# A change to a kernel

A Trainium2 kernel in raw Bass. Each change is traced through the code before it is run; then its result is given, and at the end why.

## The inputs

From the reference program:

~~~python
kernel_name = 'mk_cond_seq_d2_seqx_r8_66cf1c'
~~~

The reference program's inputs, by name, type and shape:

~~~text
x: float32 [32, 128, 128]
cond_256: float32 [32, 32]
fside_BxS_0: float32 [32, 128]
L0_cond_norm_w: float32 [128, 32]
L0_cond_up_w: float32 [1024, 128]
L0_cond_down_w: float32 [128, 512]
L1_cond_W_t1: float32 [128, 32]
L1_cond_b_t1: float32 [128]
L1_cond_W_t2: float32 [128, 128]
L1_cond_b_t2: float32 [128]
L1_cond_W_c: float32 [768, 128]
L1_cond_b_c: float32 [768]
L1_cond_W_qkv: float32 [384, 128]
L1_cond_b_qkv: float32 [384]
L1_cond_W_o: float32 [128, 128]
L1_cond_b_o: float32 [128]
L1_cond_W_f1: float32 [512, 128]
L1_cond_b_f1: float32 [512]
L1_cond_W_f2: float32 [128, 512]
L1_cond_b_f2: float32 [128]
~~~

## The kernel

This version passes the check below. Parts that the changes do not touch are left out, as marked.

~~~python
from contextlib import ExitStack
import numpy as np
import concourse.bass as bass
from concourse import mybir
F32 = mybir.dt.float32
BF16 = mybir.dt.bfloat16
ALU = mybir.AluOpType
ACT = mybir.ActivationFunctionType
X_AXIS = mybir.AxisListType.X
P = 128
B = 32
D = 128
C = 32
FF = 512
FC = FF // P
NH = 16
DH = D // NH
GRP = 4
GT = GRP * P
NG = B // GRP
NQ = 4
HQ = NH // NQ
VW = 32
# ... lines 24 to 28 left out
ROUND = 1.5 * 2.0 ** 23
# ... lines 30 to 34 left out
    at, out = 0, {}
# ... lines 36 to 42 left out
class Count:
    def __init__(self, eng, i, width):
        self.eng, self.i, self.width, self.kept = eng, i, width, {}
        self.static = isinstance(i, int)
    def at(self, c, times=1, plus=0, now=False):
        by, add = self.width * times, c * times + plus
        if self.static:
            return by * self.i + add
        if (by, add) not in self.kept:
            self.kept[by, add] = self.eng.snap(self.i * by + add)
            if now:
                self.eng.to_reg(self.kept[by, add])
        return self.kept[by, add]
    def per(self, width):
        other = Count(self.eng, self.i, width)
        other.kept = self.kept
        return other
    def live(self, c, total):
        return not self.static or 0 <= self.width * self.i + c < total
# ... lines 62 to 68 left out
def build(nc, x, first, early, late, cond, out):
    x_d = x.rearrange("b t d -> t b d")
    out_d = out.rearrange("b t d -> t b d")
    with ExitStack() as ctx:
        def sb(name, shape, dt=F32):
            return ctx.enter_context(nc.sbuf_tensor(name, shape, dt))
        def sem(name):
            return ctx.enter_context(nc.semaphore(name))
        def sems(name, n):
            return [sem(f"{name}{k}") for k in range(n)]
        x_tok = sb("x_tok", [P, B * D])
# ... lines 80 to 89 left out
        def wl(name):
            a, b = LATE_AT[name]
            return w_late[:, a:b]
        eye = wf("eye")
        eye_b = sb("eye_b", [P, P], BF16)
        ones = sb("ones", [P, P])
        scale0 = sb("scale0", [D, B])
# ... lines 97 to 99 left out
        mods = sb("mods", [D, 6, B])
# ... lines 101 to 107 left out
        ssq = sb("ssq", [P, B])
        ms = sb("ms", [P, B])
# ... lines 110 to 115 stand in the diff
        hid = sb("hid", [P, 2, FF])
        amax = sb("amax", [P, 4])
        qstep = sb("qstep", [P, 4])
        qscale = sb("qscale", [P, 4])
        ystep = sb("ystep", [P, 4])
        hrnd = sb("hrnd", [P, 2, FF])
        hint = sb("hint", [P, 2, FF], BF16)
        hintT = sb("hintT", [P, 2, FC, P], BF16)
        stats = sb("stats", [P, GRP, 6])
        mv = sb("mv", [P, GRP, 2])
        var_e = sb("var_e", [P, GRP])
        rstd = sb("rstd", [P, GRP])
        neg_mean = sb("neg_mean", [P, GRP])
        shift = sb("shift", [P, GRP])
        xn_tile = sb("xn_tile", [P, 2, D])
        xc = sb("xc", [P, GRP, D])
        xn = sb("xn", [P, GRP, D])
        h1T = sb("h1T", [D, GRP, P])
        q_f = sb("q_f", [D, GT])
        k_f = sb("k_f", [D, GT])
        q_rest = sb("q_rest", [D, GT])
        k_rest = sb("k_rest", [D, GT])
        q_part = sb("q_part", [D, 3, GT], BF16)
        k_part = sb("k_part", [D, 3, GT], BF16)
# ... lines 140 to 150 left out
        oT = sb("oT", [D, B * P])
        projT = sb("projT", [D, GRP, P])
        g_act = sb("g_act", [P, FC, GT])
# ... lines 154 to 156 left out
        def bank(n):
            return psum[:, n, :]
        x_loaded = sems("x_loaded", NG // 2)
        first_loaded, early_loaded, late_loaded, cond_loaded = sem("first_loaded"), sem("early_loaded"), sem("late_loaded"), sem("cond_loaded")
        const_set, half_set, eye_b_set, k_const_set, v_const_set = (
            sem(n) for n in ("const_set", "half_set", "eye_b_set", "k_const_set", "v_const_set"))
        scale0_mm, scale0_set, t1_mm, t1_set, t2_mm, t2_set, c_set, mods_mm, mods_set = (
            sem(n) for n in ("scale0_mm", "scale0_set", "t1_mm", "t1_set", "t2_mm", "t2_set", "c_set", "mods_mm", "mods_set"))
        wabs_set, wabs_mm, wstep_set, winv_set, wrnd_set, wint_set, wtern_set, wternT_mm, wternT_set = (
            sem(n) for n in ("wabs_set", "wabs_mm", "wstep_set", "winv_set", "wrnd_set", "wint_set", "wtern_set", "wternT_mm", "wternT_set"))
# ... lines 167 to 174 stand in the diff
            sem("b_" + n) for n in ("m1", "mrest", "m2", "m", "mT_mm", "mT", "m_stacked", "oraw", "o4", "oinv", "otok", "oT_mm", "oT"))
        c_proj_mm, c_proj, c_res_mm, c_x2, c_stats, c_mv, c_var, c_rstd, c_xc, c_xn, c_xT, c_h2T, c_f2_mm, c_yT, c_y_mm, c_out, stored = (
            sem("c_" + n) for n in ("proj_mm", "proj", "res_mm", "x2", "stats", "mv", "var", "rstd", "xc", "xn", "xT", "h2T", "f2_mm", "yT", "y_mm", "out", "stored"))
        c_f1_mm, c_gelu = sems("c_f1_mm", FC), sems("c_gelu", FC)
        block = ctx.enter_context(nc.Block())
        def mm(o, w, m, start=True, stop=True):
            return nc.tensor.matmul(o, w, m, start=start, stop=stop)
        def tile_cols(t, off, n=1):
            return t[:, off:off + n * D] if isinstance(off, int) else t[:, bass.ds(off, n * D)]
        def col(t, c):
            return t[:, c:c + 1] if isinstance(c, int) else t[:, bass.ds(c, 1)]
        @block.sync
        def _(sp):
# ... lines 188 to 197 left out
            def attention(t):
                two = t.per(2)
                for j in range(8):
# ... lines 201 to 210 left out
                    if j % 4 == 3:
                        send_max()
                        if stacks:
                            ready, exps_done = two.at(g + 1, now=True), t.at(b + 1, now=True)
# ... lines 215 to 249 left out
        def _(pe):
# ... lines 251 to 262 left out
            def transpose_down():
                pe.wait_ge(wtern_set, 1)
                pe.wait_ge(eye_b_set, 1)
                for f in range(FC):
                    last = nc.tensor.transpose(bank(5).bitcast(BF16)[:, f * P:(f + 1) * P], w_tern[:, f * P:(f + 1) * P], eye_b[:, :])
                last.then_inc(wternT_mm, 1)
            def modulations():
# ... lines 270 to 272 left out
                for n in range(6):
                    last = mm(bank(7)[:, n * B:(n + 1) * B], wl("cw")[:, n * D:(n + 1) * D], c_act[:, :])
                last.then_inc(mods_mm, 1)
            def gated_mlp(t):
                for j in range(4):
# ... lines 278 to 281 left out
                    if t.static and t.i == 1 and j == 2:
                        modulations()
                    if t.static and t.i == 2 and j == 3:
                        pe.wait_ge(mods_set, 6)
                    if t.static and t.i == 0 and j == 2:
                        pe.wait_ge(early_loaded, 16)
                    if t.live(j - 1, B):
                        pe.wait_ge(a_xn, t.at(j))
                        if t.live(j - 2, B):
                            pe.wait_ge(a_h0T, t.at(j - 1))
                        nc.tensor.transpose(bank(0)[:, 0:P], xn0[:, (j - 1) % 2, :], eye).then_inc(a_xT, 1)
                    if t.live(j - 2, B):
                        n = j % 2
                        pe.wait_ge(a_h0T, t.at(j - 1))
# ... lines 296 to 306 stand in the diff
                            pe.wait_ge(wternT_set, 1)
                        pe.wait_ge(a_hint, t.at(j - 3))
                        if t.live(j - 5, B):
                            pe.wait_ge(a_hintT, t.at(j - 4))
                        for f in range(FC):
                            last = nc.tensor.transpose(bank(5).bitcast(BF16)[:, f * P:(f + 1) * P],
                                                       hint[:, n, f * P:(f + 1) * P], eye_b[:, :])
                        last.then_inc(a_hintT_mm, 1)
                    if t.live(j - 2, B):
# ... lines 316 to 318 left out
                        mm(bank(3 + n), h0T[:, n, :], we("up")[:, 0:FF]).then_inc(a_val_mm, 1)
                    if t.live(j - 5, B):
                        n = (j - 5) % 2
                        pe.wait_ge(a_hintT, t.at(j - 4))
                        if t.live(j - 6, B):
                            pe.wait_ge(a_x1, t.at(j - 5))
# ... lines 325 to 330 stand in the diff
                        mm(bank(1), wl("wq"), h1T[:, :, :]).then_inc(g_q_mm, 1)
                        mm(bank(2), wl("wk"), h1T[:, :, :]).then_inc(g_k_mm, 1)
            passes(pe, 4, 3, 8, 11, gated_mlp)
            pe.wait_ge(a_h1T, B)
            pe.wait_ge(g_k, 1)
            def scores(c, q, sem_, k_rows, base):
                qs, ks, t0 = q_st[c // 4], k_st[c // 4], (c % 4) * P
                for h in range(HQ):
                    qh, kh = qs[0:k_rows, q * HQ + h, t0:t0 + P], ks[0:k_rows, q * HQ + h, t0:t0 + P]
# ... lines 340 to 345 stand in the diff
                    b, pb = j - 8, j - 6
                    on, pre = t.live(b, B), t.live(pb, B)
                    g = j // 4
                    first_group = t.static and t.i == 0 and g == 0
                    def exp_pass(q):
                        if not on:
                            return
                        if q == 0:
                            pe.wait_ge(m_stacked, t.at(b + 1, 16))
                        if q >= 2:
                            pe.wait_ge(b_exp[q - 2], t.at(b + 1))
                        if q == 1 and t.live(b - 2, B):
                            pe.wait_ge(b_oT, t.at(b - 1))
                        scores(b % 8, q, b_s2[q], K_EXP, 2)
# ... lines 360 to 370 left out
                    def weigh(q):
# ... lines 372 to 376 left out
                        for r in range(HQ):
                            last = mm(bank(4)[VW * r:VW * (r + 1), q * P:(q + 1) * P],
                                      v_aug[:, g % 2, b % 4, q * HQ + r, :], probs[:, q, r, :])
                        last.then_inc(b_av[q], 1)
                    def to_tokens(c):
                        pe.wait_ge(b_oraw, t.at(c + 1))
                        for s in range(NQ):
                            last = nc.tensor.transpose(bank(5)[:, s * P:(s + 1) * P], o_raw[:, s, :], eye)
                        last.then_inc(b_o4, 1)
                    def to_features(c):
                        pe.wait_ge(b_otok, t.at(c + 1))
                        nc.tensor.transpose(bank(7)[:, 0:P], o_tok[:, :, :, :].rearrange("p a b c -> p (a b c)"), eye).then_inc(b_oT_mm, 1)
# ... lines 389 to 394 left out
                        if t.live(b + 1, B):
                            pe.wait_ge(b_m, t.at(b + 2))
# ... lines 397 to 411 stand in the diff
                        weigh(0)
                        max_pass(0)
                        max_pass(1)
                        exp_pass(3)
# ... lines 416 to 424 left out
                    else:
                        exp_pass(1)
# ... lines 427 to 430 left out
                        if t.live(b - 1, B):
                            to_tokens(b - 1)
                        if j % 4 == 3:
                            wait_for_max()
                            exp_pass(2)
                            transpose_max()
# ... lines 437 to 442 stand in the diff
                            pe.wait_ge(g_k, two.at(g))
                            for s in range(GRP):
                                last = mm(bank(6)[:, s * D:(s + 1) * D], h1T[:, s, :], wl("wv"))
                            last.then_inc(g_v_mm, 1)
                        weigh(0)
                        max_pass(2)
                        exp_pass(3)
# ... lines 450 to 457 left out
                    if t.static and t.i == B // 8 and j == 7:
# ... lines 459 to 464 stand in the diff
                def up(f):
                    if t.live(-2, NG):
                        if f == 0:
                            pe.wait_ge(c_h2T, t.at(-1))
                        if f >= 2:
                            pe.wait_ge(c_gelu[f - 2], t.at(-1))
                        elif t.live(-3, NG):
# ... lines 472 to 497 stand in the diff
                        pe.wait_ge(c_out, t.at(-3))
                    for s in range(GRP):
                        last = nc.tensor.transpose(bank(6)[:, s * P:(s + 1) * P], yT[:, s, :], eye)
                    last.then_inc(c_y_mm, 1)
                if t.live(-2, NG):
                    if t.live(-3, NG):
                        pe.wait_ge(c_yT, t.at(-2))
                    for f in range(FC):
                        pe.wait_ge(c_gelu[f], t.at(-1))
                        last = mm(bank(5), wl("f2")[:, f * D:(f + 1) * D], g_act[:, f, :], f == 0, f == FC - 1)
                    last.then_inc(c_f2_mm, 1)
            passes(pe, 1, 4, 8, NG + 3, mlp)
        @block.scalar
        def _(act):
# ... lines 512 to 515 left out
            nc.scalar.activation(t1[:, :], bank(1)[:, 0:B], ACT.Silu, bias=wf("b_t1")).then_inc(t1_set, 1)
            act.wait_ge(t2_set, 1)
            nc.scalar.activation(c_act[:, :], t2[:, :], ACT.Silu).then_inc(c_set, 1)
            def squares(tiles):
                for b in tiles:
                    if b % (2 * GRP) in (0, GRP):
                        act.wait_ge(x_loaded[b // (2 * GRP)], 16)
                    nc.scalar.activation(tile_cols(oT, b * D), tile_cols(x_tok, b * D), ACT.Square,
                                         accum_out=col(ssq, b)).then_inc(ssq_act, 1)
# ... lines 525 to 542 stand in the diff
                            act.wait_ge(g_shift, t.per(1).at(-1))
                        if t.live(j - 13, B):
# ... lines 545 to 557 stand in the diff
                                             bias=col(mods[:, 1, :], t.at(j - 12)), scale=col(mods[:, 0, :], t.at(j - 12))).then_inc(a_h1T, 1)
                    if t.static and t.i < 2:
                        b = 2 * GRP + 3 * (4 * t.i + j)
                        squares(range(b, b + 3))
                    if t.static and t.i == 2 and j == 3:
                        act.wait_ge(mods_set, 6)
                    if t.static and t.i == 8 and j == 2:
                        act.wait_ge(late_loaded, 16)
                        act.wait_ge(g_q_mm, 1)
                        nc.scalar.activation(q_f[:, :], bank(1), ACT.Identity, bias=wl("b_q")).then_inc(g_q, 1)
                        act.wait_ge(g_k_mm, 1)
# ... lines 569 to 574 stand in the diff
                    b = j - 8
                    on = t.live(b, B)
# ... lines 577 to 580 left out
                    def save_features(c):
                        act.wait_ge(b_oT_mm, t.at(c + 1))
                        nc.scalar.activation(tile_cols(oT, t.at(c, P)), bank(7)[:, 0:P], ACT.Identity,
                                             bias=wl("b_v")).then_inc(b_oT, 1)
                    def exps(q):
                        act.wait_ge(b_s2[q], t.at(b + 1))
                        nc.scalar.activation(probs[:, q, :, :].rearrange("p a b -> p (a b)"), bank(2 + q % 2), ACT.Exp,
                                             scale=DH ** -0.5).then_inc(b_exp[q], 1)
# ... lines 589 to 607 left out
                    if j % 4 == 0 and two.live(g - 1, NG):
                        act.wait_ge(g_v_mm, two.at(g))
                        if t.static and t.i == 0:
                            act.wait_ge(v_const_set, 2)
                        nc.scalar.copy(v_aug[:, (g - 1) % 2, :, :, 0:DH].rearrange("p s h d -> p (s h) d"),
                                       bank(6).rearrange("p (sh d) -> p sh d", d=DH)).then_inc(g_v, 1)
# ... lines 614 to 617 left out
                    if j % 4 == 2 and two.live(g, NG) and not first_group:
                        act.wait_ge(g_q_mm, two.at(g + 1))
                        if two.live(g - 1, NG):
                            act.wait_ge(g_q_split, two.at(g))
                        nc.scalar.activation(q_f[:, :], bank(6), ACT.Identity, bias=wl("b_q")).then_inc(g_q, 1)
                    if t.static and t.i == B // 8 and j == 7:
# ... lines 624 to 629 stand in the diff
                        act.wait_ge(c_f1_mm[f], t.at(-1))
                        if f == 0 and t.live(-3, NG):
                            act.wait_ge(c_f2_mm, t.at(-2))
                        nc.scalar.activation(g_act[:, f, :], bank(2 + f % 2), ACT.Gelu_apprx_tanh,
                                             bias=wl("b_f1")[:, f:f + 1]).then_inc(c_gelu[f], 1)
            passes(act, 1, 4, 8, NG + 3, mlp)
        @block.vector
        def _(dve):
# ... lines 638 to 640 left out
            v.memset(round_c[:, :], ROUND).then_inc(half_set, 1)
            v.memset(zero_c[:, :], 0.0).then_inc(half_set, 1)
# ... lines 643 to 680 left out
            def gated_mlp(t):
                for j in range(4):
# ... lines 683 to 685 left out
                    if t.static and t.i == 1 and j == 3:
                        dve.wait_ge(mods_mm, 1)
                        dve.wait_ge(late_loaded, 16)
                        for n in range(6):
                            v.tensor_scalar(mods[:, n, :], bank(7)[:, n * B:(n + 1) * B], wl("b_c")[:, n:n + 1], None, ALU.add).then_inc(mods_set, 1)
# ... lines 691 to 697 left out
                    elif t.live(j - 6, B):
                        dve.wait_ge(a_x1, t.at(j - 5))
# ... lines 700 to 711 stand in the diff
                        m = (j - 5) % 4
                        xs = tile_cols(x_tok, t.at(j - 5, D))
# ... lines 714 to 737 stand in the diff
                    if t.static and t.i == 2 and j == 0:
                        dve.wait_ge(ssq_act, 7 * GRP)
                        mean_squares(5 * GRP, 8 * GRP)
# ... lines 741 to 747 stand in the diff
                    b, pb = j - 8, j - 6
                    on, pre = t.live(b, B), t.live(pb, B)
                    g = j // 4
                    def maxima(q):
                        if pre:
                            dve.wait_ge(b_s[q], t.at(pb + 1))
                            v.tensor_reduce(mx[:, pb % 2, q * HQ:(q + 1) * HQ], bank(q % 2).rearrange("p (h k) -> p h k", h=HQ),
                                            X_AXIS, ALU.max).then_inc(b_max[q], 1)
# ... lines 756 to 772 left out
                    if pre:
                        m, parts = mx[:, pb % 2, :], m_part[:, pb % 2, :, :]
                        dve.wait_ge(b_max[3], t.at(pb + 1))
                        v.tensor_scalar(parts[:, 0, :], m, -1.0, None, ALU.mult).then_inc(b_m1, 1)
                        dve.wait_ge(b_m1, t.at(pb + 1))
                        v.scalar_tensor_tensor(m_rest[:, :], m, -1.0, parts[:, 0, :], ALU.mult, ALU.subtract).then_inc(b_mrest, 1)
# ... lines 779 to 781 left out
                        v.tensor_tensor(parts[:, 2, :], m_rest[:, :], parts[:, 1, :], ALU.subtract).then_inc(b_m, 1)
                    if two.live(g, NG) and not (t.static and t.i == 0 and g == 0):
                        if j % 4 == 2:
                            first_part(g_q, q_f, q_part, g_q_split, q_stacked, g_q0, two, g)
                        if j % 4 == 3:
# ... lines 787 to 820 stand in the diff
                        dve.wait_ge(stored, t.at(-3, 16))
                    v.tensor_tensor(out_t[:, :, :].rearrange("p a b -> p (a b)"), bank(6),
                                    tile_cols(x_tok, t.at(-3, GT), GRP), ALU.add).then_inc(c_out, 1)
                if t.live(-2, NG):
                    dve.wait_ge(c_f2_mm, t.at(-1))
                    for s in range(GRP):
                        last = v.tensor_scalar(yT[:, s, :], bank(5)[:, s * P:(s + 1) * P], bf2,
                                               col(mods[:, 5, :], t.at(-2, GRP, s)), ALU.add, ALU.mult)
                    last.then_inc(c_yT, 1)
            passes(dve, 1, 4, 8, NG + 3, mlp)
        @block.gpsimd
        def _(pool):
# ... lines 833 to 836 left out
            pool.wait_ge(half_set, 4)
            def rms(g, ms_ready):
# ... lines 839 to 852 stand in the diff
                                zero_c[:, :].to_broadcast([P, GT]), ALU.add).then_inc(g_h1T, 1)
# ... lines 854 to 872 stand in the diff
                        if t.live(j - 5, B):
                            pool.wait_ge(a_hintT_mm, t.at(j - 4))
# ... lines 875 to 883 stand in the diff
                    if t.static:
                        for g, ms_ready in {(0, 1): [(1, 2)], (1, 1): [(2, 3)], (1, 2): [(3, 3)], (1, 3): [(4, 3)],
# ... lines 886 to 888 left out
                            pool.wait_ge(rstd0_set, NG)
                    if t.static and t.i == 8 and j == 0:
# ... lines 891 to 897 stand in the diff
                p.tensor_tensor(xc[:, :, :], tile_cols(x_tok, off, GRP).rearrange("p (s d) -> p s d", s=GRP),
                                mv[:, :, 0].unsqueeze(2).to_broadcast([P, GRP, D]), ALU.subtract).then_inc(xc_set, 1)
                pool.wait_ge(var_set, n)
                p.tensor_tensor(rstd[:, :], var_e[:, :], half[:, 0:GRP], ALU.pow).then_inc(rstd_set, 1)
                pool.wait_ge(rstd_set, n)
                pool.wait_ge(xc_set, n)
                p.tensor_tensor(xn[:, :, :], xc[:, :, :], rstd[:, :].unsqueeze(2).to_broadcast([P, GRP, D]), ALU.mult).then_inc(xn_set, 1)
            def attention(t):
                two = t.per(2)
                for j in range(8):
                    g = j // 4
                    if two.live(g, NG) and not (t.static and t.i == 0 and g == 0):
# ... lines 910 to 946 left out
~~~

## The check

Each version is built for the chip and then run in the instruction-level simulator with its race detector on. The run must end, and the outputs must be finite and agree with the reference within bounds. A version can fail by a data race, a semaphore race, a deadlock, NaN or inf, wrong values, a read of memory that it has not written, or a refusal by the build. The simulator fills memory that was never written with NaN and refuses most reads of bytes that still belong to an earlier tile.

## Change 1, to the kernel above

~~~diff
--- before.py
+++ after.py
@@ -110,6 +110,7 @@
         half = sb("half", [P, B])
         rstd0 = sb("rstd0", [P, B])
         round_c, zero_c, eps_c = sb("round_c", [P, 1]), sb("zero_c", [P, 1]), sb("eps_c", [P, 1])
+        warm = sb("warm", [P, 1])
         xn0 = sb("xn0", [P, 2, D])
         h0T = sb("h0T", [D, 2, P])
         gate = sb("gate", [P, 2, FF])
@@ -167,8 +168,8 @@
         ssq_act, ssq_dve, ms_set, rstd0_set = sem("ssq_act"), sem("ssq_dve"), sem("ms_set"), sem("rstd0_set")
         a_xn, a_xT, a_h0T, a_gate_mm, a_val_mm, a_gate, a_hid, a_amax, a_qstep, a_qscale, a_ystep, a_hrnd, a_hint, a_hintT_mm, a_hintT, a_y_mm, a_x1, a_stats, a_mv, a_ln, a_lnT, a_h1T = (
             sem("a_" + n) for n in ("xn", "xT", "h0T", "gate_mm", "val_mm", "gate", "hid", "amax", "qstep", "qscale", "ystep", "hrnd", "hint", "hintT_mm", "hintT", "y_mm", "x1", "stats", "mv", "ln", "lnT", "h1T"))
-        g_var, g_mean, g_rstd, g_shift, g_h1T, g_q_mm, g_k_mm, g_v_mm, g_q, g_k, g_q0, g_k0, g_v, g_split = (
-            sem("g_" + n) for n in ("var", "mean", "rstd", "shift", "h1T", "q_mm", "k_mm", "v_mm", "q", "k", "q0", "k0", "v", "split"))
+        g_var, g_mean, g_rstd, g_shift, g_h1T, g_q_mm, g_k_mm, g_v_mm, g_q, g_k, g_q0, g_k0, g_v, g_q_rest, g_k_rest = (
+            sem("g_" + n) for n in ("var", "mean", "rstd", "shift", "h1T", "q_mm", "k_mm", "v_mm", "q", "k", "q0", "k0", "v", "q_rest", "k_rest"))
         g_q_split, g_k_split, q_stacked, k_stacked = sem("g_q_split"), sem("g_k_split"), sem("q_stacked"), sem("k_stacked")
         b_s, b_max, b_s2, b_exp, b_av = (sems("b_" + n, NQ) for n in ("s", "max", "s2", "exp", "av"))
         b_m1, b_mrest, b_m2, b_m, b_mT_mm, b_mT, m_stacked, b_oraw, b_o4, b_oinv, b_otok, b_oT_mm, b_oT = (
@@ -296,11 +297,6 @@
                         if t.live(j - 4, B):
                             pe.wait_ge(a_gate, t.at(j - 3))
                         mm(bank(1 + n), h0T[:, n, :], we("up")[:, FF:2 * FF]).then_inc(a_gate_mm, 1)
-                    if t.live(j - 12, B):
-                        pe.wait_ge(a_ln, t.at(j - 11))
-                        if t.live(j - 13, B):
-                            pe.wait_ge(a_h1T, t.at(j - 12))
-                        nc.tensor.transpose(bank(7)[:, 0:P], xn_tile[:, j % 2, :], eye).then_inc(a_lnT, 1)
                     if t.live(j - 4, B):
                         n = j % 2
                         if t.static and t.i == 1 and j == 0:
@@ -325,6 +321,11 @@
                         for f in range(FC):
                             last = mm(bank(6)[:, 0:D], hintT[:, n, f, :], w_ternT[:, f, :], f == 0, f == FC - 1)
                         last.then_inc(a_y_mm, 1)
+                    if t.live(j - 12, B):
+                        pe.wait_ge(a_ln, t.at(j - 11))
+                        if t.live(j - 13, B):
+                            pe.wait_ge(a_h1T, t.at(j - 12))
+                        nc.tensor.transpose(bank(7)[:, 0:P], xn_tile[:, j % 2, :], eye).then_inc(a_lnT, 1)
                     if t.static and t.i == 8 and j == 2:
                         pe.wait_ge(g_h1T, 1)
                         pe.wait_ge(a_gate, B)
@@ -340,6 +341,18 @@
                     w, m = (qh, kh) if k_rows == K_MAX else (kh, qh)
                     last = mm(bank(base + q % 2)[:, h * P:(h + 1) * P], w, m)
                 last.then_inc(sem_, 1)
+            def output_projection(t, to):
+                mm(bank(to), wl("wo"), tile_cols(oT, t.at(0, GT), GRP)).then_inc(c_proj_mm, 1)
+            def residual(t, to):
+                pe.wait_ge(c_proj, t.at(1))
+                for s in range(GRP):
+                    last = nc.tensor.transpose(bank(to)[:, s * P:(s + 1) * P], projT[:, s, :], eye)
+                last.then_inc(c_res_mm, 1)
+            def normalized_features(t, to):
+                pe.wait_ge(c_xn, t.at(1))
+                for s in range(GRP):
+                    last = nc.tensor.transpose(bank(to)[:, s * P:(s + 1) * P], xn[:, s, :], eye)
+                last.then_inc(c_xT, 1)
             def attention(t):
                 two = t.per(2)
                 for j in range(8):
@@ -397,15 +410,17 @@
                     def project(weights, ready, done):
                         pe.wait_ge(ready, two.at(g + 1))
                         mm(bank(6), wl(weights), h1T[:, :, :]).then_inc(done, 1)
-                    exp_pass(0)
-                    if j % 4 == 2:
-                        exp_pass(1)
-                        if t.live(b - 1, B):
-                            to_tokens(b - 1)
+                    def project_q():
                         if two.live(g, NG) and not first_group:
                             if two.live(g - 1, NG):
                                 pe.wait_ge(g_v, two.at(g))
                             project("wq", g_h1T, g_q_mm)
+                    exp_pass(0)
+                    if j % 4 == 2 and not (t.static and t.i == 0):
+                        exp_pass(1)
+                        if t.live(b - 1, B):
+                            to_tokens(b - 1)
+                        project_q()
                         wait_for_max()
                         exp_pass(2)
                         transpose_max()
@@ -437,6 +452,8 @@
                         else:
                             transpose_max()
                             exp_pass(2)
+                        if j % 4 == 2:
+                            project_q()
                         if j % 4 == 3 and two.live(g, NG) and not first_group:
                             project("wk", g_q, g_k_mm)
                         if j % 4 == 0 and two.live(g - 1, NG):
@@ -459,6 +476,18 @@
                         to_tokens(b)
                         pe.wait_ge(b_oT, t.at(b))
                         to_features(b)
+                    if t.static and t.i == B // 8:
+                        if j == 5:
+                            pe.wait_ge(g_v, NG)
+                            output_projection(Count(pe, 0, 1), 6)
+                        if j == 6:
+                            residual(Count(pe, 0, 1), 6)
+                            pe.wait_ge(b_max[3], B)
+                            output_projection(Count(pe, 1, 1), 0)
+                        if j == 7:
+                            pe.wait_ge(c_x2, 1)
+                            normalized_features(Count(pe, 0, 1), 6)
+                            residual(Count(pe, 1, 1), 1)
             passes(pe, 8, 2, 4, 5, attention)
             pe.wait_ge(b_oT, B)
             def mlp(t):
@@ -472,26 +501,19 @@
                             pe.wait_ge(c_gelu[f + 2], t.at(-2))
                         mm(bank(2 + f % 2), wl("f1")[:, f * P:(f + 1) * P], h2T).then_inc(c_f1_mm[f], 1)
                 h2T = h1T[:, :, :]
-                if t.live(0, NG):
-                    if t.live(-1, NG):
-                        pe.wait_ge(c_proj, t.at(0))
-                    mm(bank(0), wl("wo"), tile_cols(oT, t.at(0, GT), GRP)).then_inc(c_proj_mm, 1)
+                fresh = not t.static or t.i > 1
+                if t.live(0, NG) and fresh:
+                    pe.wait_ge(c_proj, t.at(0))
+                    output_projection(t, 0)
                 up(0)
                 up(1)
-                if t.live(0, NG):
-                    pe.wait_ge(c_proj, t.at(1))
-                    if t.live(-1, NG):
-                        pe.wait_ge(c_x2, t.at(0))
-                    for s in range(GRP):
-                        last = nc.tensor.transpose(bank(1)[:, s * P:(s + 1) * P], projT[:, s, :], eye)
-                    last.then_inc(c_res_mm, 1)
+                if t.live(0, NG) and fresh:
+                    pe.wait_ge(c_x2, t.at(0))
+                    residual(t, 1)
                 up(2)
                 up(3)
-                if t.live(-1, NG):
-                    pe.wait_ge(c_xn, t.at(0))
-                    for s in range(GRP):
-                        last = nc.tensor.transpose(bank(4)[:, s * P:(s + 1) * P], xn[:, s, :], eye)
-                    last.then_inc(c_xT, 1)
+                if t.live(-1, NG) and fresh:
+                    normalized_features(Count(pe, t.i - 1, 1), 4)
                 if t.live(-3, NG):
                     pe.wait_ge(c_yT, t.at(-2))
                     if t.live(-4, NG):
@@ -525,18 +547,25 @@
             squares(range(GRP, 2 * GRP))
             def gated_mlp(t):
                 for j in range(4):
+                    if t.live(j - 1, B):
+                        act.wait_ge(a_xT, t.at(j))
+                        if t.live(j - 3, B):
+                            act.wait_ge(a_val_mm, t.at(j - 2))
+                        nc.scalar.activation(h0T[:, (j - 1) % 2, :], bank(0)[:, 0:P], ACT.Copy,
+                                             scale=col(scale0, t.at(j - 1))).then_inc(a_h0T, 1)
                     if t.live(j - 2, B):
                         n = j % 2
                         act.wait_ge(a_gate_mm, t.at(j - 1))
                         if t.live(j - 4, B):
                             act.wait_ge(a_hid, t.at(j - 3))
                         nc.scalar.activation(gate[:, n, :], bank(1 + n), ACT.Gelu).then_inc(a_gate, 1)
-                    if t.live(j - 1, B):
-                        act.wait_ge(a_xT, t.at(j))
-                        if t.live(j - 3, B):
-                            act.wait_ge(a_val_mm, t.at(j - 2))
-                        nc.scalar.activation(h0T[:, (j - 1) % 2, :], bank(0)[:, 0:P], ACT.Copy,
-                                             scale=col(scale0, t.at(j - 1))).then_inc(a_h0T, 1)
+                    if t.live(j - 3, B):
+                        n, m = (j - 3) % 2, (j - 3) % 4
+                        act.wait_ge(a_qscale, t.at(j - 2))
+                        if t.live(j - 5, B):
+                            act.wait_ge(a_hint, t.at(j - 4))
+                        nc.scalar.activation(hrnd[:, n, :], hid[:, n, :], ACT.Copy, bias=ROUND,
+                                             scale=qscale[:, m:m + 1]).then_inc(a_hrnd, 1)
                     if t.live(j - 11, B):
                         m = (j - 11) % 4
                         if m == 0:
@@ -545,13 +574,6 @@
                             act.wait_ge(a_lnT, t.at(j - 12))
                         nc.scalar.activation(xn_tile[:, (j - 11) % 2, :], tile_cols(x_tok, t.at(j - 11, D)), ACT.Identity,
                                              scale=rstd[:, m:m + 1], bias=shift[:, m:m + 1]).then_inc(a_ln, 1)
-                    if t.live(j - 3, B):
-                        n, m = (j - 3) % 2, (j - 3) % 4
-                        act.wait_ge(a_qscale, t.at(j - 2))
-                        if t.live(j - 5, B):
-                            act.wait_ge(a_hint, t.at(j - 4))
-                        nc.scalar.activation(hrnd[:, n, :], hid[:, n, :], ACT.Copy, bias=ROUND,
-                                             scale=qscale[:, m:m + 1]).then_inc(a_hrnd, 1)
                     if t.live(j - 12, B):
                         act.wait_ge(a_lnT, t.at(j - 11))
                         nc.scalar.activation(tile_cols(oT, t.at(j - 12, P)), bank(7)[:, 0:P], ACT.Identity,
@@ -569,6 +591,7 @@
                         nc.scalar.activation(k_f[:, :], bank(2), ACT.Identity, bias=wl("b_k")).then_inc(g_k, 1)
             act.wait_ge(scale0_set, 1)
             passes(act, 4, 3, 8, 11, gated_mlp)
+            nc.scalar.activation(warm[:, :], zero_c[:, :], ACT.Exp)
             def attention(t):
                 two = t.per(2)
                 for j in range(8):
@@ -624,6 +647,7 @@
                         save_raw(b)
                         save_features(b)
             passes(act, 8, 2, 4, 5, attention)
+            nc.scalar.activation(warm[:, :], zero_c[:, :], ACT.Gelu_apprx_tanh)
             def mlp(t):
                 if t.live(-2, NG):
                     for f in range(FC):
@@ -700,12 +724,14 @@
                     if t.live(j - 6, B):
                         v.bn_stats(stats[:, j % 2, :], tile_cols(x_tok, t.at(j - 6, D))).then_inc(a_stats, 1)
                     if t.live(j - 2, B):
-                        n, m = j % 2, (j - 2) % 4
+                        n = j % 2
                         dve.wait_ge(a_gate, t.at(j - 1))
                         dve.wait_ge(a_val_mm, t.at(j - 1))
                         if t.live(j - 4, B):
                             dve.wait_ge(a_hrnd, t.at(j - 3))
                         v.tensor_tensor(hid[:, n, :], bank(3 + n), gate[:, n, :], ALU.mult).then_inc(a_hid, 1)
+                    if t.live(j - 2, B):
+                        n, m = j % 2, (j - 2) % 4
                         dve.wait_ge(a_hid, t.at(j - 1))
                         v.tensor_reduce(amax[:, m:m + 1], hid[:, n, :], X_AXIS, ALU.max, apply_absolute_value=True).then_inc(a_amax, 1)
                     if t.live(j - 5, B):
@@ -714,24 +740,21 @@
                         dve.wait_ge(a_y_mm, t.at(j - 4))
                         dve.wait_ge(a_ystep, t.at(j - 4))
                         v.scalar_tensor_tensor(xs, bank(6)[:, 0:D], ystep[:, m:m + 1], xs, ALU.mult, ALU.add).then_inc(a_x1, 1)
+                    if t.live(j - 6, B):
+                        dve.wait_ge(a_stats, t.at(j - 5))
+                        if j == 2 and t.live(j - 7, B):
+                            dve.wait_ge(g_mean, t.per(1).at(-1))
                     if t.live(j - 2, B):
                         m = (j - 2) % 4
                         dve.wait_ge(a_amax, t.at(j - 1))
                         v.tensor_scalar(qstep[:, m:m + 1], amax[:, m:m + 1], 1e-5, 1.0 / 127.0, ALU.max, ALU.mult).then_inc(a_qstep, 1)
-                        if t.live(j - 6, B):
-                            dve.wait_ge(a_stats, t.at(j - 5))
-                            if j == 2 and t.live(j - 7, B):
-                                dve.wait_ge(g_mean, t.per(1).at(-1))
+                    if t.live(j - 6, B):
+                        v.bn_aggr(mv[:, (j - 6) % 4, :], stats[:, j % 2, :]).then_inc(a_mv, 1)
+                    if t.live(j - 2, B):
+                        m = (j - 2) % 4
                         dve.wait_ge(a_qstep, t.at(j - 1))
                         v.reciprocal(qscale[:, m:m + 1], qstep[:, m:m + 1]).then_inc(a_qscale, 1)
                         v.tensor_scalar(ystep[:, m:m + 1], qstep[:, m:m + 1], w_step[:, :], None, ALU.mult).then_inc(a_ystep, 1)
-                    elif t.live(j - 6, B):
-                        dve.wait_ge(a_stats, t.at(j - 5))
-                        if j == 2:
-                            dve.wait_ge(g_mean, t.per(1).at(-1))
-                    if t.live(j - 6, B):
-                        m = (j - 6) % 4
-                        v.bn_aggr(mv[:, m, :], stats[:, j % 2, :]).then_inc(a_mv, 1)
                     if t.static and t.i == 1 and j == 0:
                         dve.wait_ge(ssq_act, 4 * GRP)
                         mean_squares(2 * GRP, 5 * GRP)
@@ -741,7 +764,38 @@
                     if t.static and t.i == 8 and j == 3:
                         first_part(g_q, q_f, q_part, None, None, g_q0, t.per(1), -8)
                         first_part(g_k, k_f, k_part, None, None, g_k0, t.per(1), -8)
+                        dve.wait_ge(g_q0, 1)
+                        v.tensor_tensor(q_rest[:, :], q_f[:, :], q_part[:, 0, :], ALU.subtract).then_inc(g_q_rest, 1)
+                        dve.wait_ge(g_q_rest, 1)
+                        v.tensor_copy(q_part[:, 1, :], q_rest[:, :]).then_inc(g_q_rest, 1)
+                        dve.wait_ge(g_q_rest, 2)
+                        v.tensor_tensor(q_part[:, 2, :], q_rest[:, :], q_part[:, 1, :], ALU.subtract).then_inc(g_q_split, 1)
             passes(dve, 4, 3, 8, 11, gated_mlp)
+            def gate_projection(t, of):
+                dve.wait_ge(c_proj_mm, t.at(1))
+                for s in range(GRP):
+                    last = v.tensor_scalar(projT[:, s, :], bank(of)[:, s * P:(s + 1) * P], wl("b_o"),
+                                           col(mods[:, 4, :], t.at(0, GRP, s)), ALU.add, ALU.mult)
+                last.then_inc(c_proj, 1)
+            def second_residual(t, of):
+                xs = tile_cols(x_tok, t.at(0, GT), GRP)
+                dve.wait_ge(c_res_mm, t.at(1))
+                v.tensor_tensor(xs, bank(of), xs, ALU.add).then_inc(c_x2, 1)
+            def statistics(t):
+                v.drain()
+                for s in range(GRP):
+                    v.bn_stats(stats[:, s, :], tile_cols(x_tok, t.at(0, GT, s * D)))
+                v.drain()
+                for s in range(GRP):
+                    last = v.bn_aggr(mv[:, s, :], stats[:, s, :])
+                last.then_inc(c_mv, 1)
+            def modulate(t, of):
+                dve.wait_ge(c_xT, t.at(1))
+                for s in range(GRP):
+                    last = v.tensor_scalar(h1T[:, s, :], bank(of)[:, s * P:(s + 1) * P],
+                                           col(mods[:, 2, :], t.at(0, GRP, s)), col(mods[:, 3, :], t.at(0, GRP, s)),
+                                           ALU.mult, ALU.add)
+                last.then_inc(c_h2T, 1)
             def attention(t):
                 two = t.per(2)
                 for j in range(8):
@@ -787,34 +841,29 @@
                             first_part(g_k, k_f, k_part, g_k_split, k_stacked, g_k0, two, g)
                     if t.static and t.i == B // 8 and j == 7:
                         normalize(b)
+                    if t.static and t.i == B // 8:
+                        one, second = Count(dve, 0, 1), Count(dve, 1, 1)
+                        if j == 5:
+                            gate_projection(one, 6)
+                        if j == 6:
+                            second_residual(one, 6)
+                            statistics(one)
+                        if j == 7:
+                            gate_projection(second, 0)
+                            modulate(one, 6)
+                            second_residual(second, 1)
+                            dve.wait_ge(c_xn, 1)
+                            statistics(second)
             passes(dve, 8, 2, 4, 5, attention)
             def mlp(t):
-                bo, bf2 = wl("b_o"), wl("b_f2")
-                if t.live(0, NG):
-                    dve.wait_ge(c_proj_mm, t.at(1))
-                    for s in range(GRP):
-                        last = v.tensor_scalar(projT[:, s, :], bank(0)[:, s * P:(s + 1) * P], bo,
-                                               col(mods[:, 4, :], t.at(0, GRP, s)), ALU.add, ALU.mult)
-                    last.then_inc(c_proj, 1)
-                    xs = tile_cols(x_tok, t.at(0, GT), GRP)
-                    dve.wait_ge(c_res_mm, t.at(1))
-                    if t.live(-1, NG):
-                        dve.wait_ge(c_xn, t.at(0))
-                    v.tensor_tensor(xs, bank(1), xs, ALU.add).then_inc(c_x2, 1)
-                    v.drain()
-                    for s in range(GRP):
-                        v.bn_stats(stats[:, s, :], tile_cols(x_tok, t.at(0, GT, s * D)))
-                    v.drain()
-                    for s in range(GRP):
-                        last = v.bn_aggr(mv[:, s, :], stats[:, s, :])
-                    last.then_inc(c_mv, 1)
-                if t.live(-1, NG):
-                    dve.wait_ge(c_xT, t.at(0))
-                    for s in range(GRP):
-                        last = v.tensor_scalar(h1T[:, s, :], bank(4)[:, s * P:(s + 1) * P],
-                                               col(mods[:, 2, :], t.at(-1, GRP, s)), col(mods[:, 3, :], t.at(-1, GRP, s)),
-                                               ALU.mult, ALU.add)
-                    last.then_inc(c_h2T, 1)
+                bf2, fresh = wl("b_f2"), not t.static or t.i > 1
+                if t.live(0, NG) and fresh:
+                    gate_projection(t, 0)
+                    dve.wait_ge(c_xn, t.at(0))
+                    second_residual(t, 1)
+                    statistics(t)
+                if t.live(-1, NG) and fresh:
+                    modulate(Count(dve, t.i - 1, 1), 4)
                 if t.live(-3, NG):
                     dve.wait_ge(c_y_mm, t.at(-2))
                     if t.live(-4, NG):
@@ -839,14 +888,16 @@
                 pool.wait_ge(ms_set, ms_ready)
                 p.tensor_tensor(rstd0[:, g * GRP:(g + 1) * GRP], ms[:, g * GRP:(g + 1) * GRP], half[:, 0:GRP], ALU.pow).then_inc(rstd0_set, 1)
             rms(0, 1)
-            def other_parts(t, g):
-                for full, part, rest, ready, done in ((q_f, q_part, q_rest, g_q0, g_q_split), (k_f, k_part, k_rest, g_k0, g_k_split)):
+            def other_parts(t, g, operands="qk"):
+                for name, full, part, rest, ready, step, done in (
+                        ("q", q_f, q_part, q_rest, g_q0, g_q_rest, g_q_split), ("k", k_f, k_part, k_rest, g_k0, g_k_rest, g_k_split)):
+                    if name not in operands:
+                        continue
                     pool.wait_ge(ready, t.at(g + 1))
-                    p.tensor_tensor(rest[:, :], full[:, :], part[:, 0, :], ALU.subtract).then_inc(g_split, 1)
-                    k = 4 if full is k_f else 2
-                    pool.wait_ge(g_split, t.at(g, 4, k - 1))
-                    p.tensor_tensor(part[:, 1, :], rest[:, :], zero_c[:, :].to_broadcast([P, GT]), ALU.add).then_inc(g_split, 1)
-                    pool.wait_ge(g_split, t.at(g, 4, k))
+                    p.tensor_tensor(rest[:, :], full[:, :], part[:, 0, :], ALU.subtract).then_inc(step, 1)
+                    pool.wait_ge(step, t.at(g, 2, 1))
+                    p.tensor_tensor(part[:, 1, :], rest[:, :], zero_c[:, :].to_broadcast([P, GT]), ALU.add).then_inc(step, 1)
+                    pool.wait_ge(step, t.at(g, 2, 2))
                     p.tensor_tensor(part[:, 2, :], rest[:, :], part[:, 1, :], ALU.subtract).then_inc(done, 1)
             def group_h1T(off):
                 p.tensor_tensor(h1T[:, :, :].rearrange("p s t -> p (s t)"), tile_cols(oT, off, GRP),
@@ -854,19 +905,16 @@
             def gated_mlp(t):
                 for j in range(4):
                     ln, one = j == 2 and t.live(-8, B), t.per(1)
-                    if ln:
-                        if t.live(-12, B):
-                            pool.wait_ge(g_shift, one.at(-2))
-                        pool.wait_ge(a_mv, t.at(-4))
-                        p.tensor_tensor(var_e[:, :], mv[:, :, 1], eps_c[:, :].to_broadcast([P, GRP]), ALU.add).then_inc(g_var, 1)
-                        p.tensor_tensor(neg_mean[:, :], zero_c[:, :].to_broadcast([P, GRP]), mv[:, :, 0], ALU.subtract).then_inc(g_mean, 1)
                     if t.static and t.i < 3 and j == 0:
                         pool.wait_ge(rstd0_set, t.i + 1)
-                    if t.live(j, B):
-                        if t.live(j - 2, B):
-                            pool.wait_ge(a_xT, t.at(j - 1))
-                        p.tensor_tensor(xn0[:, j % 2, :], tile_cols(x_tok, t.at(j, D)),
-                                        col(rstd0, t.at(j)).to_broadcast([P, D]), ALU.mult).then_inc(a_xn, 1)
+                    def rms_normalize(c):
+                        if t.live(c, B):
+                            if t.live(c - 2, B):
+                                pool.wait_ge(a_xT, t.at(c - 1))
+                            p.tensor_tensor(xn0[:, c % 2, :], tile_cols(x_tok, t.at(c, D)),
+                                            col(rstd0, t.at(c)).to_broadcast([P, D]), ALU.mult).then_inc(a_xn, 1)
+                    if j < 3:
+                        rms_normalize(j)
                     if t.live(j - 3, B):
                         n = (j - 3) % 2
                         pool.wait_ge(a_hrnd, t.at(j - 2))
@@ -875,9 +923,18 @@
                         p.tensor_tensor(hint[:, n, :], hrnd[:, n, :], round_c[:, :].to_broadcast([P, FF]), ALU.subtract).then_inc(a_hint, 1)
                     if ln:
                         if t.live(-12, B):
+                            pool.wait_ge(g_shift, one.at(-2))
+                        pool.wait_ge(a_mv, t.at(-4))
+                        p.tensor_tensor(var_e[:, :], mv[:, :, 1], eps_c[:, :].to_broadcast([P, GRP]), ALU.add).then_inc(g_var, 1)
+                        p.tensor_tensor(neg_mean[:, :], zero_c[:, :].to_broadcast([P, GRP]), mv[:, :, 0], ALU.subtract).then_inc(g_mean, 1)
+                    if ln:
+                        if t.live(-12, B):
                             pool.wait_ge(a_ln, t.at(-8))
                         pool.wait_ge(g_var, one.at(-1))
                         p.tensor_tensor(rstd[:, :], var_e[:, :], half[:, 0:GRP], ALU.pow).then_inc(g_rstd, 1)
+                    if j == 2:
+                        rms_normalize(3)
+                    if ln:
                         pool.wait_ge(g_mean, one.at(-1))
                         pool.wait_ge(g_rstd, one.at(-1))
                         p.tensor_tensor(shift[:, :], neg_mean[:, :], rstd[:, :], ALU.mult).then_inc(g_shift, 1)
@@ -891,7 +948,7 @@
                         pool.wait_ge(a_h1T, GRP)
                         group_h1T(0)
                     if t.static and t.i == 8 and j == 3:
-                        other_parts(one, -8)
+                        other_parts(one, -8, "k")
             passes(pool, 4, 3, 8, 11, gated_mlp)
             def normalize(t, off, mv_set, var_set, rstd_set, xc_set, xn_set, n):
                 p.tensor_tensor(var_e[:, :], mv[:, :, 1], eps_c[:, :].to_broadcast([P, GRP]), ALU.add).then_inc(var_set, 1)
~~~

### Trace

1. The diff in order.
- `warm`, a [P, 1] SBUF buffer, is added. `g_split` becomes `g_q_rest` and `g_k_rest`.
- PE `gated_mlp`: the `xn_tile` transpose into bank 7 moves behind the y matmuls.
- PE attention: three helpers are added; trip 0 with `j % 4 == 2` takes the else branch, with `project_q()` there; trip 4 gets mlp work on banks 6, 0 and 1.
- PE mlp: `fresh` skips trips 0 and 1.
- ScalarE: h0T precedes gate and hrnd precedes ln; two `warm` activations are added.
- VectorE: `bn_aggr` sits between qstep and reciprocal; the first q split moves here; mlp helpers run in trip 4.
- Pool: split counts change, `rms_normalize(3)` runs at j = 2, and the var/mean ops come later.

2. Does any ScalarE reorder close a cycle? At step J (item numbers), PE does xT(J-1), gate(J-2), hintT(J-4), val(J-2), y(J-5), lnT(J-12). ScalarE does h0T(J-1), gate(J-2), hrnd(J-3), ln(J-11), h1T(J-12). h0T(J-1) needs xT(J-1), issued before gate, and `a_val_mm` J-2, from step J-1. hrnd needs qscale of J-3, VectorE step J-1. lnT(J-12) needs `a_ln` J-11, written by ScalarE at J-1, and `a_h1T` J-12, also J-1. ln overwrites the slot of J-13 after `a_lnT` J-12. Every edge points back or to an earlier place in the same step.

3. Pool at j = 2, step 4i+2: `rms_normalize(2)`, hint(4i-1), var/mean, rstd, `rms_normalize(3)`, shift. Can the rstd wait hold up what ScalarE needs? It waits for `a_ln` 4i-8, the ln of item 4i-9 at ScalarE step 4i+2. Before that ln, ScalarE needs xT(4i+1), whose `a_xn` Pool issued at j = 1; gate(4i); and qscale(4i-1) from VectorE step 4i+1. None needs Pool past the hint. `rms_normalize(3)` waits for `a_xT` 4i+2, which PE issues early in step 4i+2, so slot 1 is free. For i = 0 it waits for 2; for i = 8 item 35 is not live.

4. VectorE's `g_mean` wait, at j = 2 with item 4i-5 live, asks for i-1. At i = 2 that is 1, which Pool posts in step 10 after `a_mv` 4 (VectorE step 9). At i = 8 the old elif asked for the same 7. At i = 9 item 32 is not live. `bn_aggr` still follows both waits, so mv[0] is not overwritten early.

5. The first q split: VectorE waits `g_q0` 1, writes `q_rest` (`g_q_rest` 1), copies to `q_part[:, 1, :]` (2), then posts `g_q_split` 1. Pool's first k call is `other_parts(one, -8, "k")`: ready 1, steps 2·8-16+1 = 1 and 2. For group 1, width 2, i = 0, g = 1: steps 3 and 4. Can Pool's increments of `g_q_split` or `g_q_rest` meet VectorE's waits? Pool's group-1 q work waits for `g_q0` 2, posted by a later VectorE instruction fed by `g_q` 2, which ScalarE issues only after `g_q_split` 1. The two writers are chained, and so are their uses of `q_rest` and `q_f`.

6. Attention trip 0, j = 6: b = -2, pb = 0, g = 1. `project_q` waits for `g_v` 1, from V at j = 4. Bank 6 is then free. The first max passes depend on stacking of group 0, which precedes this projection's result. At j = 2 `first_group` skips it. Lines 427-430 are left out, but the other `else` steps already run there with pb live at j = 7, and nothing printed makes those passes depend on `g_q_mm` 2.

7. Trip 4: b = 24+j, pb = 26+j. At j = 5 PE waits for `g_v` 8; the last V projection was at j = 0, so bank 6 is idle. It reads oT columns 0-511, saved for b = 0..3; PE's `b_oT` waits are far past 4. VectorE reads bank 6, posting `c_proj` 1. At j = 6 `residual` waits for that before rewriting bank 6; VectorE adds it and posts `c_x2` 1. At j = 7 PE waits for `c_x2` 1 and `c_xn` 1 before the next write. Each bank 6 write follows the previous read.

8. Bank 0 at j = 6: `b_max[3]` 32 comes after the maxima of pb = 31 (j = 5), so the score reads of banks 0 and 1 are over. projT: `gate_projection(second)` overwrites it after `c_res_mm` 1 and `c_proj_mm` 2, both behind the first residual's reads. h1T: `modulate(one)` waits for `c_xT` 1, issued by PE after its last wv matmul.

9. Does the tail deadlock? VectorE j = 7: `normalize(31)`, gate (`c_proj_mm` 2 from PE j = 6), modulate (`c_xT` 1), residual (`c_res_mm` 2). PE j = 7: tokens of 31, which feed that normalize, and features of 31, served by it, then features needing `c_xn` 1. Pool needs `c_mv` 1, posted at j = 6, once it has left attention; its mlp lines are left out. VectorE waits for `c_xn` 1 before rewriting mv. No edge returns to a later step.

10. mlp trips 0 and 1 have nothing live now. Trip 2: PE waits `c_proj` 2, writes bank 0; up uses `c_h2T` 1; residual waits `c_x2` 2; features of group 1 need `c_xn` 2 into bank 4, whose old contents were read before `b_oraw` 32. Modulate of group 1 waits for `c_xT` 2, issued after up(3) read h1T. VectorE's `c_xn` 2 guards mv. Trip 3 rewrites bank 4 after `c_h2T` 2. In the dynamic trips `Count(pe, t.i - 1, 1)` gives i for `at(1)`. The last features come at i = 8, group 7.

11. `warm` reads `zero_c`, set by a VectorE memset. ScalarE prints no `half_set` wait; is it ordered? Pool waits for `half_set` 4, then posts `a_xn`, PE `a_xT`, ScalarE waits for it: ordered. Nobody reads `warm`; its second write follows the first on ScalarE's queue, which the Trainium skill describes as strict FIFO, with many waited-on increments between. Exp of 0 and gelu of 0 are finite.

12. The riskiest new access is the bank 6 reuse in trip 4, closed by `pe.wait_ge(g_v, NG)`, `c_proj` and `c_x2`; next is the shared `g_q_split`, closed through `g_q0` 2. No fault is found. Some risk stays with Pool's unseen mlp lines and the hidden else lines. The forecast is a pass.

Verdict before the run: it passes the check (chance of passing: 89 in 100).

### Result

The version passed the check.

## Why change 1 passed

A near version failed with a semaphore race:

~~~text
SemaphoreRace: DVE (I-4049) waits for semaphore $170 g_split >= 1, which can be met by DVE (I-4047) (incremented it to 1) and also by Pool (I-5125) (incremented it to 2): on hardware the wait may pass after either.
~~~

From that version to this one:

~~~diff
--- before.py
+++ after.py
@@ -169,6 +169,6 @@
         a_xn, a_xT, a_h0T, a_gate_mm, a_val_mm, a_gate, a_hid, a_amax, a_qstep, a_qscale, a_ystep, a_hrnd, a_hint, a_hintT_mm, a_hintT, a_y_mm, a_x1, a_stats, a_mv, a_ln, a_lnT, a_h1T = (
             sem("a_" + n) for n in ("xn", "xT", "h0T", "gate_mm", "val_mm", "gate", "hid", "amax", "qstep", "qscale", "ystep", "hrnd", "hint", "hintT_mm", "hintT", "y_mm", "x1", "stats", "mv", "ln", "lnT", "h1T"))
-        g_var, g_mean, g_rstd, g_shift, g_h1T, g_q_mm, g_k_mm, g_v_mm, g_q, g_k, g_q0, g_k0, g_v, g_split = (
-            sem("g_" + n) for n in ("var", "mean", "rstd", "shift", "h1T", "q_mm", "k_mm", "v_mm", "q", "k", "q0", "k0", "v", "split"))
+        g_var, g_mean, g_rstd, g_shift, g_h1T, g_q_mm, g_k_mm, g_v_mm, g_q, g_k, g_q0, g_k0, g_v, g_q_rest, g_k_rest = (
+            sem("g_" + n) for n in ("var", "mean", "rstd", "shift", "h1T", "q_mm", "k_mm", "v_mm", "q", "k", "q0", "k0", "v", "q_rest", "k_rest"))
         g_q_split, g_k_split, q_stacked, k_stacked = sem("g_q_split"), sem("g_k_split"), sem("q_stacked"), sem("k_stacked")
         b_s, b_max, b_s2, b_exp, b_av = (sems("b_" + n, NQ) for n in ("s", "max", "s2", "exp", "av"))
@@ -766,8 +766,8 @@
                         first_part(g_k, k_f, k_part, None, None, g_k0, t.per(1), -8)
                         dve.wait_ge(g_q0, 1)
-                        v.tensor_tensor(q_rest[:, :], q_f[:, :], q_part[:, 0, :], ALU.subtract).then_inc(g_split, 1)
-                        dve.wait_ge(g_split, 1)
-                        v.tensor_copy(q_part[:, 1, :], q_rest[:, :]).then_inc(g_split, 1)
-                        dve.wait_ge(g_split, 2)
+                        v.tensor_tensor(q_rest[:, :], q_f[:, :], q_part[:, 0, :], ALU.subtract).then_inc(g_q_rest, 1)
+                        dve.wait_ge(g_q_rest, 1)
+                        v.tensor_copy(q_part[:, 1, :], q_rest[:, :]).then_inc(g_q_rest, 1)
+                        dve.wait_ge(g_q_rest, 2)
                         v.tensor_tensor(q_part[:, 2, :], q_rest[:, :], q_part[:, 1, :], ALU.subtract).then_inc(g_q_split, 1)
             passes(dve, 4, 3, 8, 11, gated_mlp)
@@ -890,13 +890,13 @@
             rms(0, 1)
             def other_parts(t, g, operands="qk"):
-                for name, full, part, rest, ready, done in (("q", q_f, q_part, q_rest, g_q0, g_q_split), ("k", k_f, k_part, k_rest, g_k0, g_k_split)):
+                for name, full, part, rest, ready, step, done in (
+                        ("q", q_f, q_part, q_rest, g_q0, g_q_rest, g_q_split), ("k", k_f, k_part, k_rest, g_k0, g_k_rest, g_k_split)):
                     if name not in operands:
                         continue
                     pool.wait_ge(ready, t.at(g + 1))
-                    p.tensor_tensor(rest[:, :], full[:, :], part[:, 0, :], ALU.subtract).then_inc(g_split, 1)
-                    k = 4 if full is k_f else 2
-                    pool.wait_ge(g_split, t.at(g, 4, k - 1))
-                    p.tensor_tensor(part[:, 1, :], rest[:, :], zero_c[:, :].to_broadcast([P, GT]), ALU.add).then_inc(g_split, 1)
-                    pool.wait_ge(g_split, t.at(g, 4, k))
+                    p.tensor_tensor(rest[:, :], full[:, :], part[:, 0, :], ALU.subtract).then_inc(step, 1)
+                    pool.wait_ge(step, t.at(g, 2, 1))
+                    p.tensor_tensor(part[:, 1, :], rest[:, :], zero_c[:, :].to_broadcast([P, GT]), ALU.add).then_inc(step, 1)
+                    pool.wait_ge(step, t.at(g, 2, 2))
                     p.tensor_tensor(part[:, 2, :], rest[:, :], part[:, 1, :], ALU.subtract).then_inc(done, 1)
             def group_h1T(off):
~~~

The place that could most easily have broken is the split of the first group's q, which the change moves to VectorE while Pool still splits that group's k with `other_parts(one, -8, "k")`. Both engines run their chains at the same time, and nothing printed orders one chain's increments against the other's.

In the near version both chains incremented `g_split`. The message names the result: DVE's wait for `g_split >= 1` could be met by DVE's own increment (I-4047) or by Pool's (I-5125). VectorE could then read `q_rest` before its subtraction had landed.

The passing version gives q `g_q_rest` and k `g_k_rest`. VectorE waits with `dve.wait_ge(g_q_rest, 1)` and `dve.wait_ge(g_q_rest, 2)`; Pool's k call counts only `g_k_rest`, to 1 and 2. Pool's next q split, for group 1, starts at `g_q_rest` 3, behind `pool.wait_ge(ready, t.at(g + 1))`, that is `g_q0` 2, which follows VectorE's first split on its own queue.

The deciding rule is that a wait must not be satisfiable by an increment that it does not count and that is ordered neither after the wait nor after the increments that it counts; the message shows such a wait. In the kernel before the change Pool alone incremented `g_split`, each stage behind a wait on the one before within an operand, which protected it.

On a chip. No chip run of this version is shown, and a pass in the simulator leaves that open.

The trace in hindsight. The forecast was right. Step 5 decided it: it asked whether Pool's increments could meet VectorE's waits and closed that through `g_q0` 2, `g_q` 2 and `g_q_split` 1. It left implicit that k's steps 1 and 2 fall on `g_k_rest`, the separation that the near run shows to matter.

Step 9 infers, without a printed line, that "Pool needs `c_mv` 1, posted at j = 6, once it has left attention; its mlp lines are left out": Pool's mlp code and most of its attention code are not printed, so the place of that wait is unknown. The pass settles that no deadlock arises there in the simulator, and likewise the doubt about the left-out else lines in step 6. Step 10's "mlp trips 0 and 1 have nothing live now" is too wide: the printed code shows it for PE, ScalarE and VectorE only, while Pool's mlp is not printed and Pool must still post `c_xn` 1 and 2 for these two groups.

To carry over. When part of a chain moves to another engine, check every semaphore that both engines then increment: each increment that a wait does not count and that could satisfy it must be ordered after that wait or after the increments that it counts.
